# A change to a kernel

A Trainium2 kernel in raw Bass. Each change is traced through the code before it is run; then its result is given, and at the end why.

## The inputs

From the reference program:

~~~python
kernel_name = 'mk_flamingo_gated_d1_seqx_r8_ae8b08'
~~~

The reference program's inputs, by name, type and shape:

~~~text
x: float32 [128, 64, 128]
ctx_1024: float32 [128, 64, 128]
mask_BxS2_ik0: int32 [128, 64]
g_xattn: float32 [1]
g_ffn: float32 [1]
L0_xattn_WQ: float32 [128, 128]
L0_xattn_WK: float32 [128, 128]
L0_xattn_WV: float32 [128, 128]
L0_xattn_WO: float32 [128, 128]
L0_ffn_gate_w: float32 [8, 128]
L0_ffn_gate_b: float32 [8]
L0_ffn_w1: float32 [8, 128, 128]
L0_ffn_b1: float32 [8, 128]
L0_ffn_w3: float32 [8, 128, 128]
L0_ffn_b3: float32 [8, 128]
L0_ffn_w2: float32 [8, 128, 128]
L0_ffn_b2: float32 [8, 128]
L0_ffn_ws1: float32 [256, 128]
L0_ffn_bs1: float32 [256]
L0_ffn_ws3: float32 [256, 128]
L0_ffn_bs3: float32 [256]
L0_ffn_ws2: float32 [128, 256]
L0_ffn_bs2: float32 [128]
~~~

## The kernel

This version passes the check below. Parts that the changes do not touch are left out, as marked.

~~~python
import concourse.bass as bass
from concourse import mybir
from contextlib import ExitStack
BATCH, SEQ, DIM, HEADS = 128, 64, 128, 16
DK = DIM // HEADS
EXPERTS, INTER, TOPK, SHARED = 8, 128, 2, 256
TOKENS = BATCH * SEQ
TILE = 128
TILES = TOKENS // TILE
UT = 2
UNITS = TILES // UT
UTOK = UT * TILE
UB = UTOK // SEQ
HALF = SEQ // 2
NEG = -1.0e30
EPS = 1e-5
SCORE_SCALE = float(DK) ** -0.5
HG = 4
# ... lines 19 to 25 stand in the diff
ETILE = 256
REGION = TOKENS + ETILE
SPARE = EXPERTS * REGION
ETILES = (TOPK * TOKENS // ETILE + EXPERTS - 1 + 1) // 2 * 2
# ... lines 30 to 36 stand in the diff
    def __init__(self, k, first, units):
        self.k, self.first, self.units = k, first, units
        self.last = first + units - 1
        self.tiles = UT * units
        self.place = first % RING
        self.slots = slice(self.place * UT, (self.place + units) * UT)
        assert self.place + units <= RING
def all_groups():
    first, found = 0, []
    for k, units in enumerate(GROUP_UNITS):
# ... lines 47 to 50 left out
GROUPS = all_groups()
GROUP_OF = [g for g in GROUPS for _ in range(g.units)]
ENDING = {g.last: g for g in GROUPS}
def rows_sent(u):
    return 16 * TOPK * UT * (u // RING + 1)
def copies_landed(g):
    return 16 * sum(1 for o in GROUPS if o.place == g.place and o.k <= g.k)
def is_unit(n):
    return 0 <= n < UNITS
class Links:
    def __init__(self, engine, sem):
        self.engine, self.sem, self.count = engine, sem, 0
    def done(self, ins):
        ins.then_inc(self.sem, 1)
        self.count += 1
    def wait(self, apart=False):
        if apart:
            wait_apart(self.engine, (self.sem, self.count))
        else:
            self.engine.wait_ge(self.sem, self.count)
def wait_apart(engine, *waits):
    for s, v in waits:
        engine.wait_ge(s, v)
    engine.nop(nofuse=True)
def spread(ap, axis, n):
    wide = ap.unsqueeze(axis)
    shape = list(wide.shape)
    shape[axis] = n
    return wide.broadcast_to(shape)
def build_program(nc, x, inputs_t, mask, attention_w, shared_w, experts, consts, dest_rows, pad_rows, out):
    f32, bf16, i32, u32 = mybir.dt.float32, mybir.dt.bfloat16, mybir.dt.int32, mybir.dt.uint32
    ALU, ACT, AX = mybir.AluOpType, mybir.ActivationFunctionType, mybir.AxisListType
    routed = nc.dram_tensor("routed_rows", [SPARE + SPARES * ETILE, ROW], f32, kind="Internal").ap()
    results = nc.dram_tensor("expert_results", [TOPK * TOKENS + PADS * ETILE, DIM], f32, kind="Internal").ap()
    ctx = ExitStack()
    with ctx:
        def sb(name, shape, dt=f32):
            return ctx.enter_context(nc.sbuf_tensor(name, shape, dt))
        def sem(name):
            return ctx.enter_context(nc.semaphore(name))
        X = sb("X", [128, TILES, DIM])
        X2T = sb("X2T", [128, TOKENS])
        CST = sb("CST", [128, consts.shape[1]])
        DEST = sb("DEST", [128, TOPK, TILES], i32)
        at = {}
        pos = 0
# ... lines 97 to 103 stand in the diff
        ONES = sb("ONES", [128, 128], bf16)
        BASE = sb("BASE", [128, EXPERTS], bf16)
        TG = sb("TG", [128, 2])
        NM, MASKED = sb("NM", [128, TILES]), sb("MASKED", [128, TILES])
        CARRY = sb("CARRY", [128, EXPERTS], bf16)
        AW = sb("AW", [128, attention_w.shape[1]])
        WQ_IN, WK, WV, WO = (AW[:, i * DIM:(i + 1) * DIM] for i in range(4))
        GW, GB = AW[:, 4 * DIM:4 * DIM + EXPERTS], AW[:, 4 * DIM + EXPERTS:4 * DIM + 2 * EXPERTS]
# ... lines 112 to 116 left out
        BS = SW[:, 2 * SHARED + SHARED // 128 * DIM:2 * SHARED + SHARED // 128 * DIM + 4].rearrange("p (w c) -> p w c", w=2)
# ... lines 118 to 121 left out
        BANKS = ctx.enter_context(nc.psum_tensor("BANKS", [128, 8, 512], f32))
        PS = [BANKS[:, i, :] for i in range(8)]
        with ExitStack() as own:
            def sa(name, shape, dt=f32):
                return own.enter_context(nc.sbuf_tensor(name, shape, dt))
# ... lines 127 to 140 left out
            PT = sa("PT", [128, 4, 512])
# ... lines 142 to 154 left out
            PF = sa("PF", [128, GT, TOPK])
            IDX = sa("IDX", [128, TOPK, RING * UT], i32)
            STAGE = sa("STAGE", [128, TOPK, RING * UT, ROW])
# ... lines 158 to 163 stand in the diff
            scattered = [sem(f"scattered{r}") for r in range(RING)]
            stage_in = [sem(f"stage_in{r}") for r in range(RING)]
            (stat1, stat2, rs_done, qk_ready, qk_out, v_ready, v_out, s_ready, filled, sub_done, exp_done, t_ready, pt_out,
             pv_ready, norm_done, turned, at_out, x2t_out, t1_ready, op_done, lg_done, resid, xn2_done, nl_done, e_done, w_done, oh_done,
             carry_done, idx_done, stage_dest, dve_own, pool_own) = (sem(n) for n in (
                 "stat1", "stat2", "rs_done", "qk_ready", "qk_out", "v_ready", "v_out", "s_ready", "filled", "sub_done", "exp_done",
# ... lines 170 to 182 stand in the diff
            HT = sa("HT", [128, 2, 2, ETILE])
            YB = sa("YB", [128, 2, 2, DIM])
            YW = sa("YW", [128, 2, 2, 2, DIM])
            SGS = sa("SGS", [128, 2, UTOK])
            HS = sa("HS", [128, 2, 2, UTOK])
            ZB = sa("ZB", [128, UT, DIM])
            TX, H, SH, ZP, YP = PS[0], PS[1:3], PS[3:5], PS[5], PS[6:8]
            SH_EARLY = (PS[0:2], PS[2:4])
            tiles_in = [sem(f"tiles_in{b}") for b in range(SLOTS)]
            sent = [sem(f"sent{b}") for b in range(SLOTS)]
            (count_ready, counts_known, meta_done, padded, tx_ready, tx_out, h_ready, sg_done, ht_done, y_ready, yb_done, yw_done,
             sh_ready, sgs_done, hs_done, z_ready, zb_done, x_done) = (sem(n) for n in (
                 "count_ready", "counts_known", "meta_done", "padded", "tx_ready", "tx_out", "h_ready", "sg_done", "ht_done", "y_ready",
# ... lines 196 to 209 stand in the diff
                return slice(u * UT, (u + 1) * UT)
            def slots_of(u):
                g = GROUP_OF[u]
                return range((u - g.first) * UT, (u - g.first + 1) * UT)
            def ring_of(u):
# ... lines 215 to 244 stand in the diff
            def _(sp):
                def load_x(u):
                    sp.dma_start(X[:, tiles_of(u), :], x[:, tiles_of(u), :]).then_inc(x_in[u % 2], 16)
                def load_t(u):
                    sp.dma_start(XCT[:, u % 2, :, :], inputs_t[:, u * 2 * UTOK:(u + 1) * 2 * UTOK]).then_inc(t_in[u % 2], 16)
# ... lines 250 to 256 left out
                def step(n):
# ... lines 258 to 261 left out
                    if is_unit(e):
                        sp.wait_ge(qk_out, e + 1)
                        if e >= 2:
                            sp.wait_ge(s_ready, e - 1)
                        for j in range(HG):
                            sp.dma_start(KB[j::HG, e % 2, j, :], QK[j::HG, 2, :]).then_inc(kb_in[e % 2], 16)
# ... lines 268 to 303 stand in the diff
                pe.wait_ge(consts_in, 16)
                pe.wait_ge(weights_in, 16)
                nc.tensor.matmul(M1[:, 0:DIM], CENTRE, WQ_IN, start=True, stop=True).then_inc(wq_raw, 1)
# ... lines 307 to 323 left out
                def turn(u, p, half):
                    for g in (2 * half, 2 * half + 1):
                        for c in range(2):
                            o = 256 * (g % 2) + 128 * c
                            if p is PH:
                                cols = PH[:, u % 2, g, 128 * c:128 * c + 128]
                            else:
                                cols = PL[:, u % 2, g, 2 * c:2 * c + 2, :]
                            last = nc.tensor.transpose(T[half][:, o:o + 128], cols, ident)
                    last.then_inc(t_ready, 1)
                def p_v(u, t):
                    for hp in range(HEADS // 2):
                        for b in range(UB):
                            q = slice(32 * b, 32 * b + 32)
                            o = 128 * (hp % 4) + 32 * b
                            c = (t * (HEADS // 2) + hp) * VW
                            last = nc.tensor.matmul(M0[q, c:c + VW], PT[:, 2 * (1 - t) + hp // 4, o:o + 32],
# ... lines 341 to 347 stand in the diff
                    for t in range(g.tiles - 1):
                        nc.tensor.matmul(RANKS[:, (t + 1) * EXPERTS:c], ONES[:, :], spread(OHS[:, t, :], 1, g.tiles - 1 - t),
                                         start=False, stop=False)
                    return nc.tensor.matmul(RANKS[:, 0:c], ONES[:, :], spread(CARRY[:, :], 1, g.tiles), start=False, stop=True)
# ... lines 352 to 359 left out
                def inner_ahead(unit):
                    pe.wait_ge(sub_done, 2 * UNITS)
                    pe.wait_ge(x2t_out, unit + 1)
                    pe.wait_ge(shared_in, 16)
                    inner(SH_EARLY[unit], unit)
                def step(n):
# ... lines 366 to 373 left out
                    if is_unit(u):
                        pe.wait_ge(exp_done, 2 * u + 1)
                        if u >= 1:
                            pe.wait_ge(pt_out, 4 * u - 1)
# ... lines 378 to 385 stand in the diff
                        pe.wait_ge(norm_done, w + 1)
                        for t in range(UT):
                            last = nc.tensor.transpose(M0[:, t * TILE:(t + 1) * TILE], A[:, t, :], ident)
                    if is_unit(v):
                        pe.wait_ge(xn2_done, v + 1)
# ... lines 391 to 425 left out
                    if is_unit(v):
                        pe.wait_ge(x2t_out, v + 1)
                        for t in range(UT):
                            last = nc.tensor.matmul(LOGITS[:, t * EXPERTS:(t + 1) * EXPERTS],
# ... lines 430 to 439 stand in the diff
                        pe.wait_ge(qk_out, e + 1)
                        for t in range(UT):
                            last = nc.tensor.matmul(M1[:, t * DIM:(t + 1) * DIM], XCT[:, e % 2, 1, t * TILE:(t + 1) * TILE], WV,
# ... lines 443 to 450 stand in the diff
                            last = nc.tensor.matmul(ZP[:, t * DIM:(t + 1) * DIM], HS[:, par, c, t * TILE:(t + 1) * TILE],
                                                    WS2[:, c, :], start=(c == 0), stop=(c == 1))
                    last.then_inc(z_ready, 1)
# ... lines 454 to 504 left out
            def _(act):
# ... lines 506 to 511 left out
                def copy(dst, src):
                    return nc.scalar.activation(dst, src, ACT.Copy)
                def p_out(u, c):
                    act.wait_ge(t_ready, 4 * u + c + 1)
                    if c == 0 and u >= 1:
                        act.wait_ge(pv_ready, u)
                    copy(PT[:, c, :], T[c % 2][:, :]).then_inc(pt_out, 1)
# ... lines 519 to 523 left out
                def step(n):
# ... lines 525 to 548 left out
                    if is_unit(e):
                        act.wait_ge(v_ready, e + 1)
                        for b in range(2):
                            for j in range(2):
                                copy(VX[SEQ * j:SEQ * j + SEQ, e % VBUFS, :, b, :, DK * j:DK * j + DK],
# ... lines 554 to 572 stand in the diff
                        nc.scalar.activation(SGS[:, c, :], banks[0][:, c * UTOK:(c + 1) * UTOK], ACT.Silu,
                                             bias=BS[:, 0, c:c + 1]).then_inc(sgs_done, 1)
                def early_step(m):
                    if m < EARLY:
# ... lines 577 to 582 stand in the diff
                    if is_step(it, j):
                        for p in range(2):
                            act.wait_ge(h_ready, 2 * n + p + 1)
                            nc.scalar.activation(SG[:, p, :], H[p][:, 0:ETILE], ACT.Silu, bias=WB[:, j % SLOTS, p, 384:385]).then_inc(sg_done, 1)
# ... lines 587 to 599 left out
            def _(dve):
# ... lines 601 to 621 left out
                def statistics(u, st, mv, done):
                    for t in range(UT):
                        last = nc.vector.bn_stats(st[:, t, :], X[:, u * UT + t, :])
                    own_v.done(last)
                    own_v.wait(apart=True)
                    for t in range(UT):
                        last = nc.vector.bn_aggr(mv[:, t, :], st[:, t, :])
                    last.then_inc(done, 1)
                def softmax_shift(i):
                    own_v.done(nc.vector.tensor_reduce(out=MX[:, 1], in_=SCORES[:, :, 1], axis=AX.X, op=ALU.max))
                    own_v.wait()
                    nc.vector.tensor_tensor(PH[:, i % 2].rearrange("p g (h k) -> p g h k", h=HG), SCORES[:, :, 1],
                                            spread(MX[:, 1], 3, SEQ), ALU.subtract).then_inc(sub_done, 1)
                    own_v.done(nc.vector.tensor_reduce(out=MX[:, 0], in_=SCORES[:, :, 0, :, HALF:], axis=AX.X, op=ALU.max))
                    own_v.wait()
                    nc.vector.tensor_tensor(PL[:, i % 2, :, :, 0:HALF], SCORES[:, :, 0, :, HALF:],
# ... lines 638 to 655 stand in the diff
                    own_v.wait()
                    nc.vector.tensor_copy(IDX[:, :, g.slots].rearrange("p s t -> p t s"), PF[:, 0:n, :]).then_inc(idx_done, 1)
                    nc.vector.scalar_tensor_tensor(
                        out=STAGE[:, :, g.slots, DIM].rearrange("p s t -> p t s"), in0=EX[:, 0:n, EXPERTS:], scalar=TG[:, 1:2],
                        in1=spread(RZ[:, 0:n], 2, TOPK), op0=ALU.mult, op1=ALU.mult).then_inc(w_done, 1)
                def choose_tiles(v):
                    slots = slots_of(v)
                    dve.wait_ge(lg_done, v + 1)
                    for s in slots:
                        ins = nc.vector.max(LM[:, s, EXPERTS:], LM[:, s, 0:EXPERTS])
                    own_v.done(ins)
                    own_v.wait()
                    for s in slots:
                        ins = nc.vector.max_index(I8[:, s, :], LM[:, s, EXPERTS:], LM[:, s, 0:EXPERTS])
                    own_v.done(ins)
                def choose(g):
                    n = g.tiles
                    nc.vector.tensor_tensor(NL[:, 0:n, :], LM[:, 0:n, 0:EXPERTS + TOPK],
                                            LM[:, 0:n, EXPERTS:EXPERTS + 1].broadcast_to([128, n, EXPERTS + TOPK]), ALU.subtract
                                            ).then_inc(nl_done, 1)
                    own_v.wait()
                    own_v.done(nc.vector.tensor_tensor(OH[:, 0:n], spread(spread(iota8, 1, TOPK), 1, n),
                                                       spread(I8[:, 0:n, 0:TOPK], 3, EXPERTS), ALU.is_equal))
                    own_v.wait()
                    nc.vector.tensor_tensor(OHS[:, 0:n, :], OH[:, 0:n, 0, :], OH[:, 0:n, 1, :], ALU.add).then_inc(oh_done, 1)
# ... lines 681 to 705 stand in the diff
                    if is_unit(i):
                        dve.wait_ge(s_ready, i + 1)
                        softmax_shift(i)
# ... lines 709 to 728 left out
                        choose_tiles(v)
                    if g:
                        place(g)
# ... lines 732 to 750 stand in the diff
                        dve.wait_ge(sgs_done, 2 * m + c + 1)
                        nc.vector.scalar_tensor_tensor(out=HS[:, par, c, :], in0=banks[1][:, c * UTOK:(c + 1) * UTOK], scalar=BS[:, 1, c:c + 1],
                                                       in1=SGS[:, c, :], op0=ALU.add, op1=ALU.mult).then_inc(hs_done, 1)
# ... lines 754 to 794 left out
            def _(pool):
                own_p = Links(pool, pool_own)
                pool.wait_ge(dest_in, 16)
                pool.wait_ge(setup, SETUP)
                queue = []
                def scatter(g, s, t):
# ... lines 801 to 843 stand in the diff
                    b, turn = slot(j - 1)
                    n = SLOTS * it + j - 1
                    for p in range(2):
# ... lines 847 to 854 left out
        with ExitStack() as own:
# ... lines 856 to 888 left out
            def _(act):
                def body(it, b, first):
                    n = it * NB + b
                    act.wait_ge(out_ready, n + 1)
# ... lines 893 to 899 stand in the diff
    tables = {
        "ident": np.eye(128),
# ... lines 902 to 908 stand in the diff
        "base": (p[:, None] == 0) * np.arange(EXPERTS)[None, :] * REGION,
        "centre": np.eye(DIM) - 1.0 / DIM,
    }
    consts = np.concatenate([tables[n].astype(np.float32) for n, _ in CONST_WIDTHS], axis=1)
    dest = np.arange(TOPK)[None, :, None] * TOKENS + p[:, None, None] * TILES + np.arange(TILES)[None, None, :]
    pad = np.zeros((PADS * ETILE, ROW), np.float32)
# ... lines 915 to 924 left out
    consts, dest, pad = shape_constants(np)
# ... lines 926 to 957 left out
    rows = np.asarray(r.results[0]["out"]).reshape(UB, HALF, UNITS, UT, DIM)
    return np.ascontiguousarray(rows.transpose(2, 0, 3, 1, 4)).reshape(BATCH, SEQ, DIM)
~~~

## The check

Each version is built for the chip and then run in the instruction-level simulator with its race detector on. The run must end, and the outputs must be finite and agree with the reference within bounds. A version can fail by a data race, a semaphore race, a deadlock, NaN or inf, wrong values, a read of memory that it has not written, or a refusal by the build. The simulator fills memory that was never written with NaN and refuses most reads of bytes that still belong to an earlier tile.

## Change 1, to the kernel above

~~~diff
--- before.py
+++ after.py
@@ -19,7 +19,8 @@
 VW = 2 * DK + 2
 VBUFS = 4
 SETUP = 4 + 3 * 4 + 7
-GROUP_UNITS = (4,) * 6 + (2, 2, 1, 1, 1, 1)
+GROUP_UNITS = (4,) * 4 + (2,) * 3 + (1,) * 10
+PER_STEP = 5
 GT = UT * max(GROUP_UNITS)
 RING = 12
 ROW = DIM + 2
@@ -30,7 +31,9 @@
 SPARES = ETILES - TOPK * TOKENS // ETILE
 PADS = EXPERTS + SPARES
 WROW = 3 * INTER + 2 + DIM
-EARLY = 6
+EARLY = 5
+UNSHARED = (0, 1, 5, 9, 13, 17, 21, 25, 29)
+AHEAD = 3
 SLOTS = 8
 CG = 4
 class Group:
@@ -97,7 +100,7 @@
         for name, width in CONST_WIDTHS:
             at[name] = CST[:, pos:pos + width]
             pos += width
-        ident, iota8, tri8, iota_tiles, CENTRE = (at[n] for n in ("ident", "iota8", "tri8", "iota_tiles", "centre"))
+        ident, iota8, tri8, iota_pairs, CENTRE = (at[n] for n in ("ident", "iota8", "tri8", "iota_pairs", "centre"))
         IB = sb("IB", [128, 128], bf16)
         TRI = sb("TRI", [128, HALF], bf16)
         RANK = sb("RANK", [128, 128], bf16)
@@ -158,6 +161,8 @@
             S, T, M0, M1 = PS[0:4], PS[4:6], PS[6], PS[7]
             SCORES = BANKS[:, 0:4, :].rearrange("p g (t h k) -> p g t h k", t=UT, h=HG)
             LOGITS, RANKS = T[1][:, UTOK:UTOK + UT * EXPERTS], T[1][:, UTOK + UT * EXPERTS:UTOK + UT * EXPERTS + GT * EXPERTS]
+            LAST_WO, LAST_LOGITS, LAST_RANKS = (M1, T[1]), T[0][:, 0:UT * EXPERTS], M1[:, UTOK:UTOK + GT * EXPERTS]
+            LAST_COUNT, LAST_XT = T[1][:, 0:EXPERTS], S[3][:, 0:UTOK]
             x_in = [sem("x_in0"), sem("x_in1")]
             t_in = [sem("t_in0"), sem("t_in1")]
             kb_in = [sem("kb_in0"), sem("kb_in1")]
@@ -170,13 +175,13 @@
                  "t_ready", "pt_out", "pv_ready", "norm_done", "turned", "at_out", "x2t_out", "t1_ready", "op_done", "lg_done", "resid",
                  "xn2_done", "nl_done", "e_done", "w_done", "oh_done", "carry_done", "idx_done", "stage_dest",
                  "dve_own", "pool_own"))
-            CI, NTI, NTF = sa("CI", [1, EXPERTS], i32), sa("NTI", [1, EXPERTS], i32), sa("NTF", [1, EXPERTS])
-            UPTO, INC, SKIP = sa("UPTO", [1, EXPERTS, EXPERTS]), sa("INC", [1, EXPERTS]), sa("SKIP", [1, EXPERTS])
-            PAST = sa("PAST", [1, ETILES, EXPERTS])
-            PSKIP = sa("PSKIP", [1, ETILES, EXPERTS])
-            EOF = sa("EOF", [1, ETILES])
-            ROF, RO2 = sa("ROF", [1, ETILES]), sa("RO2", [1, ETILES])
-            META = sa("META", [1, ETILES, 2], i32)
+            a_turned, x_turned, wo_ready, logits_ready, ranks_ready = (sem(n) for n in (
+                "a_turned", "x_turned", "wo_ready", "logits_ready", "ranks_ready"))
+            CI, NTI, NTF = sa("CI", [128, EXPERTS], i32), sa("NTI", [128, EXPERTS], i32), sa("NTF", [128, EXPERTS])
+            UPTO, INC, SKIP = sa("UPTO", [128, EXPERTS, EXPERTS]), sa("INC", [128, EXPERTS]), sa("SKIP", [128, EXPERTS])
+            PAST, PSKIP = sa("PAST", [128, 2, EXPERTS]), sa("PSKIP", [128, 2, EXPERTS])
+            EOF, ROF, RO2 = sa("EOF", [128, 2]), sa("ROF", [128, 2]), sa("RO2", [128, 2])
+            META = sa("META", [128, 2, 2], i32)
             XB = sa("XB", [128, SLOTS, 2, 2, ROW])
             XTB = XCT[:, :, :, :].rearrange("p a b c -> p a (b c)")
             SG = sa("SG", [128, 2, ETILE])
@@ -196,14 +201,17 @@
                  "yb_done", "yw_done", "sh_ready", "sgs_done", "hs_done", "z_ready", "zb_done", "x_done"))
             block = own.enter_context(nc.Block())
             def run(step):
-                for n in range(-2, UNITS + 4):
+                for n in range(-2, UNITS):
                     step(n)
+            END = UNITS - 1
+            LAST = [GROUP_OF[END - 3 + k] for k in range(4)]
+            assert all(g.units == 1 for g in LAST)
             def count(n, first, last):
                 return min(max(n - first + 1, 0), last - first + 1)
             def turns(n):
-                return count(n, 2, UNITS + 2)
+                return count(n, 2, UNITS - 1)
             def t1_uses(n):
-                return count(n, 2, UNITS + 3)
+                return count(n, 2, UNITS - 1)
             def stats_taken(n):
                 return count(n, -1, UNITS + 1)
             def tiles_of(u):
@@ -215,30 +223,27 @@
                 return range(u % RING * UT, u % RING * UT + UT)
             def placing(n):
                 return ENDING.get(n - 4)
+            SP_PADS, ACT_PADS = (0, 2, 4, 6, 7), (1, 3, 5)
             def run_early(step):
                 for m in range(EARLY + 1):
                     step(m)
             STEPS = ETILES // 2
-            OWN = (0, 1, 2, 4, 5, 6)
-            OWN_LAST = (1, 2)
-            TURNS = STEPS // SLOTS
-            assert UNITS - EARLY == TURNS * len(OWN) + len(OWN_LAST) and len(OWN_LAST) <= STEPS % SLOTS
+            SHARED_STEPS = [n for n in range(STEPS) if n not in UNSHARED]
+            assert len(SHARED_STEPS) == UNITS - EARLY
             WITHIN = "the expert's number is capped, and the lists and spare tiles hold every row that follows from the counts"
             def run_b(engine, step):
                 for n in range(-1, STEPS + 1):
                     step(*(divmod(n, SLOTS) if n >= 0 else (0, -1)))
             def is_step(it, j):
-                return (not isinstance(it, int)) or 0 <= SLOTS * it + j < STEPS
-            def own_steps(it):
-                return OWN_LAST if isinstance(it, int) and it == TURNS else OWN
+                return 0 <= SLOTS * it + j < STEPS
             def has_shared(it, j):
-                return j in own_steps(it)
+                return SLOTS * it + j in SHARED_STEPS
+            def shared_unit(it, j):
+                return EARLY + SHARED_STEPS.index(SLOTS * it + j)
             def own_par(it, j):
-                return own_steps(it).index(j) % 2
-            def shared_unit(it, j):
-                return EARLY + len(OWN) * it + own_steps(it).index(j)
+                return shared_unit(it, j) % 2
             def later(it, j, m):
-                return (not isinstance(it, int)) or SLOTS * it + j >= m
+                return SLOTS * it + j >= m
             def slot(j):
                 return j % SLOTS, j // SLOTS
             @block.sync
@@ -268,36 +273,50 @@
                     if is_unit(e + 2):
                         sp.wait_ge(v_ready, e + 1)
                         load_t(e + 2)
-                    if is_unit(w) and w in ENDING:
-                        g = ENDING[w]
-                        sp.wait_ge(xn2_done, w + 1)
-                        sp.dma_start(STAGE[:, 1, g.slots, 0:DIM], STAGE[:, 0, g.slots, 0:DIM]).then_inc(stage_in[g.place], 16)
+                    if w in ENDING:
+                        copy_rows(ENDING[w])
+                def copy_rows(g):
+                    sp.wait_ge(xn2_done, g.last + 1)
+                    sp.dma_start(STAGE[:, 1, g.slots, 0:DIM], STAGE[:, 0, g.slots, 0:DIM]).then_inc(stage_in[g.place], 16)
                 run(step)
+                copy_rows(LAST[2])
+                copy_rows(LAST[3])
                 sp.dma_start(routed[SPARE:, :], pad_rows[EXPERTS * ETILE:, :]).then_inc(padded, 16)
                 sp.wait_ge(counts_known, 1)
-                for e in range(0, EXPERTS, 2):
+                for e in SP_PADS:
                     rows = sp.value_load(CI[0:1, e:e + 1], min_val=0, max_val=TOKENS)
                     sp.dma_start(routed[bass.ds(rows + e * REGION, ETILE), :], pad_rows[e * ETILE:(e + 1) * ETILE, :]).then_inc(padded, 16)
                 sp.wait_ge(pv_ready, UNITS)
                 sp.wait_ge(meta_done, 1)
-                def expert_step(it, j):
-                    if not is_step(it, j):
-                        return
-                    b, turn = slot(j)
-                    if later(it, j, SLOTS):
-                        sp.wait_ge(sent[b], 64 * (it + turn))
-                    _, places = nc.values_load_multi_w_load_instructions(
-                        META[0:1, bass.ds((SLOTS * it + j) * 2, 2), :], engines=[mybir.EngineType.SP], min_val=0,
-                        max_val=SPARE + (SPARES - 1) * ETILE, skip_runtime_bounds_check_because=WITHIN)
+                def places_of(n):
+                    return nc.values_load_multi_w_load_instructions(
+                        META[n:n + 1, :, :], engines=[mybir.EngineType.SP], min_val=0,
+                        max_val=SPARE + (SPARES - 1) * ETILE, skip_runtime_bounds_check_because=WITHIN)[1]
+                def load_weights(b, places):
                     for p in range(2):
                         expert = nc.s_assert_within(places[2 * p + 1], 0, EXPERTS - 1, skip_runtime_bounds_check_because=WITHIN)
                         sp.dma_start(WB[:, b, p, :], experts[bass.ds(expert * 128, 128), :]).then_inc(tiles_in[b], 16)
-                    if not later(it, j, 1):
-                        sp.wait_ge(padded, 16 * (EXPERTS + 1))
-                        for u in range(UNITS - RING, UNITS):
-                            sp.wait_ge(scattered[u % RING], rows_sent(u))
+                def load_rows(b, places):
                     for p in range(2):
                         sp.dma_start(XB[:, b, p, :, :], routed[bass.ds(places[2 * p], ETILE), :].rearrange("(p a) c -> p a c", a=2)).then_inc(tiles_in[b], 16)
+                first_places = [places_of(n) for n in range(AHEAD)]
+                for n in range(AHEAD):
+                    load_weights(n, first_places[n])
+                sp.wait_ge(padded, 16 * (EXPERTS + 1))
+                for u in range(UNITS - RING, UNITS):
+                    sp.wait_ge(scattered[u % RING], rows_sent(u))
+                for n in range(AHEAD):
+                    load_rows(n, first_places[n])
+                def expert_step(it, j):
+                    n = SLOTS * it + j
+                    if not AHEAD <= n < STEPS:
+                        return
+                    b, turn = slot(j)
+                    if n >= SLOTS:
+                        sp.wait_ge(sent[b], 64 * (it + turn))
+                    places = places_of(n)
+                    load_weights(b, places)
+                    load_rows(b, places)
                 run_b(sp, expert_step)
             @block.tensor
             def _(pe):
@@ -341,7 +360,7 @@
                                                     VX[:, u % VBUFS, b // 2, b % 2, hp, :], start=True, stop=True,
                                                     tile_position=(0, 32 * b), skip_group_check=True)
                     return last
-                def ranks(g):
+                def ranks(g, RANKS=RANKS):
                     c = g.tiles * EXPERTS
                     nc.tensor.matmul(RANKS[:, 0:c], RANK[:, :], OHS[:, 0:g.tiles, :], start=True, stop=False)
                     nc.tensor.matmul(RANKS[:, 0:c], ONES[:, :], spread(BASE[:, :], 1, g.tiles), start=False, stop=False)
@@ -378,8 +397,6 @@
                         turn(u, PH, 0)
                     if n >= 3:
                         pe.wait_ge(resid, count(n - 1, 2, UNITS + 1))
-                    if n == UNITS + 3:
-                        pe.wait_ge(lg_done, UNITS)
                     if is_unit(u):
                         turn(u, PH, 1)
                     if is_unit(w):
@@ -430,10 +447,6 @@
                                                     X2T[:, v * UTOK + t * TILE:v * UTOK + (t + 1) * TILE], GW, start=True, stop=True)
                     if g or is_unit(w) or is_unit(v):
                         last.then_inc(t1_ready, 1)
-                    if w == UNITS - 1:
-                        inner_ahead(0)
-                    if v == UNITS - 1:
-                        inner_ahead(1)
                     if is_unit(u):
                         p_v(u, 0).then_inc(pv_ready, 1)
                     if is_unit(e):
@@ -443,8 +456,78 @@
                                                     start=True, stop=True)
                         last.then_inc(v_ready, 1)
                 run(step)
-                pe.wait_ge(carry_done, len(GROUPS))
-                nc.tensor.matmul(M1[:, 0:EXPERTS], ONES[:, :], CARRY[:, :], start=True, stop=True).then_inc(count_ready, 1)
+                def last_ranks(k):
+                    g = LAST[k]
+                    pe.wait_ge(oh_done, g.k + 1)
+                    pe.wait_ge(carry_done, g.k)
+                    ranks(g, LAST_RANKS).then_inc(ranks_ready, 1)
+                def last_turn_a(u):
+                    pe.wait_ge(norm_done, u + 1)
+                    for t in range(UT):
+                        last = nc.tensor.transpose(M0[:, t * TILE:(t + 1) * TILE], A[:, t, :], ident)
+                    last.then_inc(a_turned, 1)
+                def last_turn_x(u):
+                    pe.wait_ge(xn2_done, u + 1)
+                    for t, s in enumerate(ring_of(u)):
+                        last = nc.tensor.transpose(LAST_XT[:, t * TILE:(t + 1) * TILE], STAGE[:, 0, s, 0:DIM], ident)
+                    last.then_inc(x_turned, 1)
+                def last_wo(u):
+                    pe.wait_ge(at_out, u + 1)
+                    for t in range(UT):
+                        last = nc.tensor.matmul(LAST_WO[u - END + 1][:, t * DIM:(t + 1) * DIM], AT[:, t * TILE:(t + 1) * TILE], WO,
+                                                start=True, stop=True)
+                    last.then_inc(wo_ready, 1)
+                def last_logits(u):
+                    pe.wait_ge(x2t_out, u + 1)
+                    for t in range(UT):
+                        last = nc.tensor.matmul(LAST_LOGITS[:, t * EXPERTS:(t + 1) * EXPERTS],
+                                                X2T[:, u * UTOK + t * TILE:u * UTOK + (t + 1) * TILE], GW, start=True, stop=True)
+                    last.then_inc(logits_ready, 1)
+                pe.wait_ge(exp_done, 2 * END + 1)
+                pe.wait_ge(pt_out, 4 * END - 1)
+                turn(END, PH, 0)
+                pe.wait_ge(resid, END - 1)
+                turn(END, PH, 1)
+                pe.wait_ge(v_out, 4 * UNITS)
+                last_ranks(0)
+                last_turn_a(END - 1)
+                pe.wait_ge(sub_done, 2 * UNITS)
+                last_turn_x(END - 2)
+                pe.wait_ge(exp_done, 2 * END + 2)
+                pe.wait_ge(filled, END + 1)
+                for half in range(2):
+                    pe.wait_ge(pt_out, 4 * END + 1 + half)
+                    turn(END, PL, half)
+                pe.wait_ge(op_done, LAST[0].k + 1)
+                last_wo(END - 1)
+                pe.wait_ge(x2t_out, END - 1)
+                pe.wait_ge(pt_out, 4 * END + 2)
+                p_v(END, 1)
+                pe.wait_ge(pt_out, 4 * END + 3)
+                last_logits(END - 2)
+                pe.wait_ge(pt_out, 4 * END + 4)
+                p_v(END, 0).then_inc(pv_ready, 1)
+                pe.wait_ge(resid, END)
+                last_ranks(1)
+                last_turn_a(END)
+                last_wo(END)
+                last_turn_x(END - 1)
+                pe.wait_ge(lg_done, END - 1)
+                last_logits(END - 1)
+                inner_ahead(0)
+                pe.wait_ge(op_done, LAST[1].k + 1)
+                last_ranks(2)
+                pe.wait_ge(x2t_out, END)
+                last_turn_x(END)
+                pe.wait_ge(lg_done, END)
+                last_logits(END)
+                inner_ahead(1)
+                pe.wait_ge(op_done, LAST[2].k + 1)
+                last_ranks(3)
+                pe.wait_ge(resid, UNITS)
+                for t in range(UT):
+                    nc.tensor.matmul(LAST_COUNT, ONES[:, :], OHS[:, t, :], start=(t == 0), stop=False)
+                nc.tensor.matmul(LAST_COUNT, ONES[:, :], CARRY[:, :], start=False, stop=True).then_inc(count_ready, 1)
                 def outer(par):
                     for t in range(UT):
                         for c in range(2):
@@ -554,19 +637,46 @@
                                      M1[SEQ * b:SEQ * b + SEQ, 0:UT * DIM].rearrange("p (t h c) -> p t h c", t=UT, c=2 * DK)
                                      [:, :, :, DK * j:DK * j + DK]).then_inc(v_out, 1)
                     if is_unit(w):
-                        act.wait_ge(rs_done, stats_taken(n))
-                        act.wait_ge(resid, w + 1)
-                        if w >= RING:
-                            act.wait_ge(scattered[w % RING], rows_sent(w - RING))
-                        for t, s in enumerate(ring_of(w)):
-                            ins = nc.scalar.activation(STAGE[:, 0, s, 0:DIM], X[:, w * UT + t, :], ACT.Identity,
-                                                       bias=NB[:, t:t + 1], scale=RS[:, UT + t:UT + t + 1])
-                        ins.then_inc(xn2_done, 1)
+                        normalise(w)
+                def normalise(w):
+                    act.wait_ge(rs_done, stats_taken(w + 2))
+                    act.wait_ge(resid, w + 1)
+                    if w >= RING:
+                        act.wait_ge(scattered[w % RING], rows_sent(w - RING))
+                    for t, s in enumerate(ring_of(w)):
+                        ins = nc.scalar.activation(STAGE[:, 0, s, 0:DIM], X[:, w * UT + t, :], ACT.Identity,
+                                                   bias=NB[:, t:t + 1], scale=RS[:, UT + t:UT + t + 1])
+                    ins.then_inc(xn2_done, 1)
+                def exponents(g):
+                    act.wait_ge(nl_done, g.k + 1)
+                    nc.scalar.activation(EX[:, 0:g.tiles, :], NL[:, 0:g.tiles, :], ACT.Exp).then_inc(e_done, 1)
+                def last_a_out(k):
+                    act.wait_ge(a_turned, k + 1)
+                    copy(AT[:, :], M0[:, 0:UTOK]).then_inc(at_out, 1)
+                def last_x_out(v):
+                    act.wait_ge(x_turned, v - END + 3)
+                    copy(X2T[:, v * UTOK:(v + 1) * UTOK], LAST_XT).then_inc(x2t_out, 1)
                 run(step)
-                act.wait_ge(counts_known, 1)
-                for e in range(1, EXPERTS, 2):
-                    rows = act.value_load(CI[0:1, e:e + 1], min_val=0, max_val=TOKENS)
-                    act.dma_start(routed[bass.ds(rows + e * REGION, ETILE), :], pad_rows[e * ETILE:(e + 1) * ETILE, :]).then_inc(padded, 16)
+                exponents(LAST[0])
+                p_out(END, 0)
+                p_out(END, 1)
+                last_a_out(0)
+                last_x_out(END - 2)
+                p_out(END, 2)
+                p_out(END, 3)
+                normalise(END - 1)
+                exponents(LAST[1])
+                last_a_out(1)
+                last_x_out(END - 1)
+                exponents(LAST[2])
+                normalise(END)
+                last_x_out(END)
+                exponents(LAST[3])
+                def pad():
+                    act.wait_ge(counts_known, 1)
+                    for e in ACT_PADS:
+                        rows = act.value_load(CI[0:1, e:e + 1], min_val=0, max_val=TOKENS)
+                        act.dma_start(routed[bass.ds(rows + e * REGION, ETILE), :], pad_rows[e * ETILE:(e + 1) * ETILE, :]).then_inc(padded, 16)
                 def gate(banks, m):
                     act.wait_ge(sh_ready, m + 1)
                     for c in range(2):
@@ -577,6 +687,8 @@
                         if m >= 1:
                             act.wait_ge(hs_done, 2 * m)
                         gate(SH_EARLY[m % 2], m)
+                    if m == 1:
+                        pad()
                 run_early(early_step)
                 def expert_step(it, j):
                     n = SLOTS * it + j
@@ -638,18 +750,20 @@
                                             spread(MX[:, 0], 3, HALF), ALU.subtract).then_inc(sub_done, 1)
                     nc.vector.tensor_copy(PL[:, i % 2, :, :, HALF:].rearrange("p g h k -> p (g h) k"),
                                           spread(spread(MASKED[:, i * UT:i * UT + 1], 1, HEADS), 3, HALF)).then_inc(filled, 1)
-                def take_indices(g):
+                def take_indices(g, RANKS=RANKS):
                     return nc.vector.tensor_tensor(OP[:, 0:g.tiles], OH[:, 0:g.tiles],
                                                    spread(RANKS[:, 0:g.tiles * EXPERTS].rearrange("p (t e) -> p t e", e=EXPERTS), 2, TOPK),
                                                    ALU.mult)
                 def place(g):
                     n = g.tiles
-                    own_v.done(nc.vector.reduce_sum(CNT[:, :], OH[:, 0:n].rearrange("p t s e -> p e t s"), AX.XY))
+                    if g is not LAST[3]:
+                        own_v.done(nc.vector.reduce_sum(CNT[:, :], OH[:, 0:n].rearrange("p t s e -> p e t s"), AX.XY))
                     dve.wait_ge(e_done, g.k + 1)
                     own_v.done(nc.vector.reduce_sum(Z[:, 0:n], EX[:, 0:n, 0:EXPERTS], AX.X))
                     dve.wait_ge(xn2_done, g.last + 1)
                     own_v.wait()
-                    nc.vector.tensor_tensor(CARRY[:, :], CARRY[:, :], CNT[:, :], ALU.add).then_inc(carry_done, 1)
+                    if g is not LAST[3]:
+                        nc.vector.tensor_tensor(CARRY[:, :], CARRY[:, :], CNT[:, :], ALU.add).then_inc(carry_done, 1)
                     own_v.done(nc.vector.reciprocal(RZ[:, 0:n], Z[:, 0:n]))
                     dve.wait_ge(op_done, g.k + 1)
                     own_v.done(nc.vector.reduce_sum(PF[:, 0:n, :], OP[:, 0:n], AX.X))
@@ -681,25 +795,53 @@
                 def chain(ins):
                     own_v.done(ins)
                     own_v.wait()
-                def count_tiles():
+                def list_tiles():
                     dve.wait_ge(counts_known, 1)
                     chain(nc.vector.tensor_scalar(NTI[:, :], CI[:, :], float(ETILE - 1), None, ALU.add))
                     chain(nc.vector.tensor_scalar(NTI[:, :], NTI[:, :], ETILE.bit_length() - 1, None, ALU.arith_shift_right))
                     chain(nc.vector.tensor_copy(NTF[:, :], NTI[:, :]))
+                    own_v.done(nc.vector.tensor_scalar(SKIP[:, :], NTF[:, :], -float(ETILE), float(REGION), ALU.mult, ALU.add))
                     chain(nc.vector.tensor_tensor(UPTO[:, :, :], spread(NTF[:, :], 1, EXPERTS),
-                                                  tri8[0:1, :].rearrange("p (a b) -> p a b", a=EXPERTS), ALU.mult))
+                                                  tri8.rearrange("p (a b) -> p a b", a=EXPERTS), ALU.mult))
                     chain(nc.vector.reduce_sum(INC[:, :], UPTO[:, :, :], AX.X))
-                    chain(nc.vector.tensor_scalar(SKIP[:, :], NTF[:, :], -float(ETILE), float(REGION), ALU.mult, ALU.add))
-                def find_experts():
-                    chain(nc.vector.tensor_tensor(PAST[:, :, :], spread(iota_tiles[0:1, :], 2, EXPERTS), spread(INC[:, :], 1, ETILES), ALU.is_ge))
-                    chain(nc.vector.tensor_tensor(PSKIP[:, :, :], PAST[:, :, :], spread(SKIP[:, :], 1, ETILES), ALU.mult))
-                def list_tiles():
-                    chain(nc.vector.reduce_sum(EOF[:, :], PAST[:, :, :], AX.X))
+                    chain(nc.vector.tensor_tensor(PAST[:, :, :], spread(iota_pairs, 2, EXPERTS), spread(INC[:, :], 1, 2), ALU.is_ge))
+                    own_v.done(nc.vector.reduce_sum(EOF[:, :], PAST[:, :, :], AX.X))
+                    chain(nc.vector.tensor_tensor(PSKIP[:, :, :], PAST[:, :, :], spread(SKIP[:, :], 1, 2), ALU.mult))
                     chain(nc.vector.reduce_sum(ROF[:, :], PSKIP[:, :, :], AX.X))
-                    chain(nc.vector.scalar_tensor_tensor(out=RO2[:, :], in0=iota_tiles[0:1, :], scalar=float(ETILE), in1=ROF[:, :],
+                    chain(nc.vector.scalar_tensor_tensor(out=RO2[:, :], in0=iota_pairs, scalar=float(ETILE), in1=ROF[:, :],
                                                          op0=ALU.mult, op1=ALU.add))
-                    chain(nc.vector.tensor_copy(META[:, :, 0], RO2[:, :]))
+                    own_v.done(nc.vector.tensor_copy(META[:, :, 0], RO2[:, :]))
+                    own_v.wait()
                     nc.vector.tensor_scalar(META[:, :, 1], EOF[:, :], float(EXPERTS - 1), None, ALU.min).then_inc(meta_done, 1)
+                def normalise_heads(u):
+                    dve.wait_ge(pv_ready, u + 1)
+                    heads = M0[:, 0:UT * 8 * VW].rearrange("p (h c) -> p h c", c=VW)
+                    own_v.done(nc.vector.reciprocal(R[:, :, :], heads[:, :, 2 * DK:VW]))
+                    own_v.wait()
+                    nc.vector.tensor_tensor(
+                        A[:, :, :].rearrange("p t (h j c) -> p (t h) j c", j=2, c=DK),
+                        heads[:, :, 0:2 * DK].rearrange("p h (j c) -> p h j c", j=2), spread(R[:, :, :], 3, DK),
+                        ALU.mult).then_inc(norm_done, 1)
+                def last_place(k):
+                    g = LAST[k]
+                    dve.wait_ge(ranks_ready, k + 1)
+                    take_indices(g, LAST_RANKS).then_inc(op_done, 1)
+                    place(g)
+                def last_residual(w):
+                    dve.wait_ge(wo_ready, w - END + 2)
+                    rows = X[:, tiles_of(w), :]
+                    nc.vector.scalar_tensor_tensor(
+                        out=rows, in0=LAST_WO[w - END + 1][:, 0:UTOK].rearrange("p (t d) -> p t d", t=UT), scalar=TG[:, 0:1],
+                        in1=rows, op0=ALU.mult, op1=ALU.add).then_inc(resid, 1)
+                    wait_apart(dve, (resid, w + 1), (rs_done, stats_taken(w + 1)))
+                    statistics(w, ST2, MV[:, UT:], stat2)
+                def last_choose(v):
+                    dve.wait_ge(logits_ready, v - END + 3)
+                    s = slots_of(v)
+                    nc.vector.tensor_tensor(LM[:, s.start:s.stop, 0:EXPERTS], LAST_LOGITS.rearrange("p (t e) -> p t e", t=UT),
+                                            spread(GB, 1, UT), ALU.add).then_inc(lg_done, 1)
+                    choose_tiles(v)
+                    choose(GROUP_OF[v])
                 def step(n):
                     e, f, i, u, w, v = n + 2, n + 1, n, n - 1, n - 2, n - 3
                     g = placing(n)
@@ -732,19 +874,20 @@
                     if v in ENDING:
                         choose(ENDING[v])
                     if is_unit(u):
-                        dve.wait_ge(pv_ready, u + 1)
-                        heads = M0[:, 0:UT * 8 * VW].rearrange("p (h c) -> p h c", c=VW)
-                        own_v.done(nc.vector.reciprocal(R[:, :, :], heads[:, :, 2 * DK:VW]))
-                        own_v.wait()
-                        nc.vector.tensor_tensor(
-                            A[:, :, :].rearrange("p t (h j c) -> p (t h) j c", j=2, c=DK),
-                            heads[:, :, 0:2 * DK].rearrange("p h (j c) -> p h j c", j=2), spread(R[:, :, :], 3, DK),
-                            ALU.mult).then_inc(norm_done, 1)
+                        normalise_heads(u)
                 run(step)
+                last_place(0)
+                last_residual(END - 1)
+                last_choose(END - 2)
+                normalise_heads(END)
+                last_place(1)
+                last_residual(END)
+                last_choose(END - 1)
+                last_place(2)
+                last_choose(END)
                 dve.wait_ge(count_ready, 1)
-                nc.vector.tensor_copy(CI[:, :], M1[0:1, 0:EXPERTS]).then_inc(counts_known, 1)
-                count_tiles()
-                find_experts()
+                nc.vector.tensor_copy(CI[:, :], LAST_COUNT).then_inc(counts_known, 1)
+                last_place(3)
                 list_tiles()
                 def shared_inner(banks, m, par):
                     for c in range(2):
@@ -801,43 +944,62 @@
                     nc.gpsimd.indirect_dma_start(
                         routed[:, :], bass.IndirectOffsetOnAxis(ap=IDX[:, s, g.slots.start + t:g.slots.start + t + 1], axis=0),
                         STAGE[:, s, g.slots.start + t, :], None).then_inc(scattered[g.place + t // UT], 16)
-                def step(n):
-                    e, f, i, u, w, v = n + 2, n + 1, n, n - 1, n - 2, n - 3
-                    g = placing(n)
-                    if is_unit(f) or is_unit(w):
-                        if is_unit(f):
-                            pool.wait_ge(stat1, f + 1)
+                def set_places(v):
+                    nc.gpsimd.tensor_copy(STAGE[:, :, ring_of(v).start:ring_of(v).stop, DIM + 1].bitcast(i32),
+                                          DEST[:, :, tiles_of(v)]).then_inc(stage_dest, 1)
+                def scale(n):
+                    f, w = n + 1, n - 2
+                    if is_unit(f):
+                        pool.wait_ge(stat1, f + 1)
+                    if is_unit(w):
+                        pool.wait_ge(stat2, w + 1)
+                    own = slice(0 if is_unit(f) else UT, 2 * UT if is_unit(w) else UT)
+                    own_p.done(nc.gpsimd.tensor_tensor(VE[:, own], MV[:, own, 1], EPSV[:, own], ALU.add))
+                    if is_unit(w):
+                        own_p.done(nc.gpsimd.tensor_scalar(NG[:, :], MV[:, UT:, 0], -1.0, None, ALU.mult))
+                        if w >= 1:
+                            pool.wait_ge(xn2_done, w)
+                    own_p.wait()
+                    own_p.done(nc.gpsimd.tensor_tensor(RS[:, own], VE[:, own], HALFNEG[:, own], ALU.pow))
+                    own_p.wait()
+                    if is_unit(w):
+                        ins = nc.gpsimd.tensor_tensor(NB[:, :], NG[:, :], RS[:, UT:], ALU.mult)
+                    if is_unit(f):
                         if is_unit(w):
-                            pool.wait_ge(stat2, w + 1)
-                        own = slice(0 if is_unit(f) else UT, 2 * UT if is_unit(w) else UT)
-                        own_p.done(nc.gpsimd.tensor_tensor(VE[:, own], MV[:, own, 1], EPSV[:, own], ALU.add))
-                        if is_unit(w):
-                            own_p.done(nc.gpsimd.tensor_scalar(NG[:, :], MV[:, UT:, 0], -1.0, None, ALU.mult))
-                            if w >= 1:
-                                pool.wait_ge(xn2_done, w)
-                        own_p.wait()
-                        own_p.done(nc.gpsimd.tensor_tensor(RS[:, own], VE[:, own], HALFNEG[:, own], ALU.pow))
-                        own_p.wait()
-                        if is_unit(w):
-                            ins = nc.gpsimd.tensor_tensor(NB[:, :], NG[:, :], RS[:, UT:], ALU.mult)
-                        if is_unit(f):
-                            if is_unit(w):
-                                own_p.done(ins)
-                            if f >= 2:
-                                pool.wait_ge(exp_done, 2 * f - 2)
-                            ins = nc.gpsimd.tensor_tensor(RQ[:, f % 2, :], RS[:, 0:UT], NM[:, tiles_of(f)], ALU.mult)
-                        ins.then_inc(rs_done, 1)
-                    if g:
-                        pool.wait_ge(xn2_done, g.last + 1)
-                        nc.gpsimd.tensor_copy(STAGE[:, :, g.slots, DIM + 1].bitcast(i32),
-                                              DEST[:, :, g.first * UT:g.first * UT + g.tiles]).then_inc(stage_dest, 1)
-                        queue.extend((g, s, t) for t in range(g.tiles) for s in range(TOPK))
-                    for _ in range(min(len(queue), 4 if n < UNITS - 5 else 6)):
+                            own_p.done(ins)
+                        if f >= 2:
+                            pool.wait_ge(exp_done, 2 * f - 2)
+                        ins = nc.gpsimd.tensor_tensor(RQ[:, f % 2, :], RS[:, 0:UT], NM[:, tiles_of(f)], ALU.mult)
+                    ins.then_inc(rs_done, 1)
+                    if is_unit(w - 1):
+                        set_places(w - 1)
+                def add_group(g):
+                    queue.extend((g, s, t) for t in range(g.tiles) for s in range(TOPK))
+                def send(count):
+                    for _ in range(min(len(queue), count)):
                         o, s, t = queue.pop(0)
                         if (s, t) == (0, 0):
-                            wait_apart(pool, (stage_dest, o.k + 1), (stage_in[o.place], copies_landed(o)), (w_done, o.k + 1), (idx_done, o.k + 1))
+                            wait_apart(pool, (stage_dest, o.last + 1), (stage_in[o.place], copies_landed(o)), (w_done, o.k + 1), (idx_done, o.k + 1))
                         scatter(o, s, t)
+                def step(n):
+                    if is_unit(n + 1) or is_unit(n - 2):
+                        scale(n)
+                    if placing(n):
+                        add_group(placing(n))
+                    send(PER_STEP)
                 run(step)
+                add_group(LAST[0])
+                send(len(queue))
+                scale(UNITS)
+                add_group(LAST[1])
+                send(2)
+                scale(UNITS + 1)
+                send(2)
+                pool.wait_ge(xn2_done, UNITS)
+                set_places(END)
+                add_group(LAST[2])
+                add_group(LAST[3])
+                send(len(queue))
                 def expert_step(it, j):
                     if not later(it, j, 1):
                         return
@@ -893,7 +1055,7 @@
                     act.dma_start(out[:, bass.ds(n * CG, CG), :], X[:, bass.ds(n * CG, CG), :]).then_inc(stored, 16)
                 run_c(act, body)
                 act.wait_ge(stored, 16 * CSTEPS)
-CONST_WIDTHS = (("ident", 128), ("same_place", 128), ("iota8", EXPERTS), ("tri8", EXPERTS * EXPERTS), ("iota_tiles", ETILES), ("tri", HALF), ("rank", 128),
+CONST_WIDTHS = (("ident", 128), ("same_place", 128), ("iota8", EXPERTS), ("tri8", EXPERTS * EXPERTS), ("iota_pairs", 2), ("tri", HALF), ("rank", 128),
                 ("ones", 128), ("base", EXPERTS), ("centre", DIM))
 def shape_constants(np):
     p = np.arange(128)
@@ -902,7 +1064,7 @@
         "same_place": p[:, None] % HALF == p[None, :] % HALF,
         "iota8": np.tile(np.arange(EXPERTS), (128, 1)),
         "tri8": np.tile((np.arange(EXPERTS)[None, :] <= np.arange(EXPERTS)[:, None]).reshape(1, -1), (128, 1)),
-        "iota_tiles": np.tile(np.arange(ETILES), (128, 1)),
+        "iota_pairs": 2 * p[:, None] + np.arange(2)[None, :],
         "tri": np.where(np.arange(HALF)[None, :] > p[:, None] % HALF, NEG, 0.0),
         "rank": p[:, None] < p[None, :],
         "ones": np.ones((128, 128)),
~~~

### Trace

1. Hunks in order.
- Constants: `GROUP_UNITS` is 4×4, 3×2, 10×1; `PER_STEP`, `EARLY = 5`, `UNSHARED`, `AHEAD = 3`.
- `iota_tiles` becomes `iota_pairs`.
- PSUM names: `LAST_WO` (banks 7, 5), `LAST_LOGITS` (4), `LAST_RANKS` (7), `LAST_COUNT` (5), `LAST_XT` (3).
- Five new semaphores; `CI`..`META` now span 128 partitions.
- `run` ends at n=31; `turns` and `t1_uses` are capped there; shared steps come from a list.
- SP: `copy_rows`, split pads, three steps loaded ahead. PE, ACT, DVE and Pool: unrolled tails. `set_places` runs per unit.

2. Constants. UNITS=32, and 16+6+10=32. Group starts are 0,4,8,12,16,18,20,22..31; places mod 12 are 0,4,8,0,4,6,8,10,11,0..7, and place+units never exceeds 12. There are 17 groups, and LAST is k=13..16, units 28..31, one unit each. ETILES=72 and STEPS=36; nine unshared steps leave 27 = 32−5, so the assert holds.

3. Does the shortened loop leave work undone? At n=31, e and f are past the end, i=31, u=30, w=29, v=28, and placing gives unit 27. The tails must supply turn and p_v for 31, A turns for 30 and 31, residuals 30 and 31, X turns and logits 29..31, and places 28..31. All are called. `turned` and `t1_ready` rise for n=2..31, matching the caps.

4. PE tail, banks 4 and 5. `turn(END, PH, 0)` waits `pt_out` 123, so c=2 of unit 30 has left bank 4. Bank 5 waits `resid` 30. The DVE lines ordering ranks, logits and residual reads within a step are left out; the old loop used this same residual count. The PL turns wait 125 and 126. Logits(29) enter bank 4 after 127, and WO(31) enters bank 5 after 128. Later logits wait `lg_done` 30 and 31. The count enters bank 5 after `resid` 32. Every visible reader is covered.

5. Bank 7. V copies end at `v_out` 128, then ranks(0). WO(30) waits `op_done` 14; ranks(1) waits `resid` 31; ranks(2) and ranks(3) wait `op_done` 15 and 16. Each rank chain closes with `stop=True` before another start, so no open group loses its written-bits, the hazard the Trainium skill's "PSUM — Partial Sum Buffer" page describes.

6. Banks 6 and 3. A(30) waits `norm_done` 31; p_v(31,1) follows `last_wo`'s `at_out` 31; A(31) waits 32. Bank 3 is first reused after `sub_done` 64, the last score subtraction. X turns 30 and 31 follow `x2t_out` 30 and 31. Does `inner_ahead(1)`, in banks 2 and 3, overwrite unit 31's turned rows? `last_logits(END)` before it waits `x2t_out` 32, so the copy has finished.

7. Deadlock, taken as a chain. `exponents(LAST[0])` needs the loop's `nl_done` 14. ACT then does p_out 0 and 1, A copy 30 and X copy 29; PE produces these as PH turns, A turn and X turn. PE's PL turns need `pt_out` 125 and 126, already given. DVE place(0) needs ranks 1 and `e_done` 14. Residual(30) needs WO(30) and `rs_done` 33; Pool increments once for n=−1..31, which is 33.

8. Continuing: Pool's first tail send needs `w_done` 14 from place(0), then scale(32) needs `stat2` 31 and `xn2_done` 30. It gives `rs_done` 34, freeing normalise(30), `exponents(LAST[1])` and A copy 31. Place(1) gives `w_done` 15, freeing send(2). Residual(31) needs WO(31) and `rs_done` 34; scale(33) gives 35 for normalise(31). Logits(30) permit choose(30), which gives `nl_done` 16, needed before normalise(31). PE does not wait for normalise(31) before supplying them. Place(2), choose(31) and ranks(3) follow. No cycle.

9. Are carried buffers overwritten early? `last_place` waits `ranks_ready`, so PE has read OHS and CARRY before CARRY changes or the next choose runs. Place(k) waits `e_done` before NL is rewritten. A is rewritten after `pv_ready` 32, behind PE's A turn of 30. AT is rewritten after A turn 31, behind WO(30).

10. Counts. `LAST[3]` skips its CARRY update; the count adds OHS of both its tiles to CARRY, with ranks(3) having waited `carry_done` 16. No visible wait asks for 17; the old one is removed. The all-ones stationary operand gives every partition the totals, so the 128-row `CI` copy reads written data.

11. `set_places(v)`. In scale, `xn2_done` w equals v+1, and normalise(v) waited for the scatter 12 units earlier, so columns DIM+1 are free. The scatter asks `o.last + 1`: unit 28 needs 29, given by scale(31). The tail sets 29, 30 and 31. Five sends per step exceed four rows queued per unit, so ring slots drain before reuse.

12. META. Partition p has tiles 2p and 2p+1; `META[n:n+1]` gives row, expert, row, expert, the old order. `own_v.wait()` uses the total count, so SKIP and EOF are covered by the following chain. Partitions past 35 give finite unused values. Twelve loaded values are live at once; the Trainium skill does not say how many registers SP has.

13. SP. Pads number 1+5+3=9, matching `16 * (EXPERTS + 1)`. The row loads wait for them and for all scatters. ACT's `pad()` at m=1 follows `hs_done` 2, which DVE gives without needing pads. Steps 0..2 need no `sent`; step 8 waits 64. Whether `WB` aliases anything is not printed; `pv_ready` and `meta_done` still precede all loads.

14. Shared steps. Unit 5 has parity 1 after early unit 4 with parity 0, so alternation holds. Step 35 is now shared; the flush runs n=36, enough for a one-step delay as `run_early` has. The expert-body lines are left out. Bank 5 is next written by `outer`; if it waits on HS, that follows the CI copy in DVE order. `j−1` at a turn boundary works arithmetically.

15. Weighing: no visible line fails. The riskiest new access is `LAST_XT` in bank 3, closed by `sub_done` 64 and the `x2t_out` waits. Residual risk is in the unprinted expert body and SP registers. The forecast is a pass.

Verdict before the run: it passes the check (chance of passing: 80 in 100).

### Result

The version passed the check. It also gave the right result on a Trainium2 chip.

## Why change 1 passed

A near version failed with a data race:

~~~text
PsumBankConflict: PSUM bank conflict (core 0): Activation READ(BANKS) and the earlier PE WRITE(BANKS) both use PSUM bank 6, partitions 0-31, and nothing orders them: the earlier instruction is PE instruction #4095 and engine Activation is only synchronized with PE instructions through #4093.
Prior Instruction I-6521 :  PE Matmult out=[dt.float32@BANKS_set+3456:[[4096, 128], [1, 128]]] in=[dt.float32@CST_set:[[754, 128], [1, 128]], dt.float32@STAGE_set+1430:[[6240, 128], [1, 128]]] start_tensor_calc=True stop_tensor_calc=True is_transpose=True tile_size=(128, 128) tile_position=(0, 0)  update:S[x_turned]++1
[cut]
~~~

From that version to this one:

~~~diff
--- before.py
+++ after.py
@@ -163,5 +163,5 @@
             LOGITS, RANKS = T[1][:, UTOK:UTOK + UT * EXPERTS], T[1][:, UTOK + UT * EXPERTS:UTOK + UT * EXPERTS + GT * EXPERTS]
             LAST_WO, LAST_LOGITS, LAST_RANKS = (M1, T[1]), T[0][:, 0:UT * EXPERTS], M1[:, UTOK:UTOK + GT * EXPERTS]
-            LAST_COUNT = T[1][:, 0:EXPERTS]
+            LAST_COUNT, LAST_XT = T[1][:, 0:EXPERTS], S[3][:, 0:UTOK]
             x_in = [sem("x_in0"), sem("x_in1")]
             t_in = [sem("t_in0"), sem("t_in1")]
@@ -470,5 +470,5 @@
                     pe.wait_ge(xn2_done, u + 1)
                     for t, s in enumerate(ring_of(u)):
-                        last = nc.tensor.transpose(M0[:, UTOK + t * TILE:UTOK + (t + 1) * TILE], STAGE[:, 0, s, 0:DIM], ident)
+                        last = nc.tensor.transpose(LAST_XT[:, t * TILE:(t + 1) * TILE], STAGE[:, 0, s, 0:DIM], ident)
                     last.then_inc(x_turned, 1)
                 def last_wo(u):
@@ -492,4 +492,5 @@
                 last_ranks(0)
                 last_turn_a(END - 1)
+                pe.wait_ge(sub_done, 2 * UNITS)
                 last_turn_x(END - 2)
                 pe.wait_ge(exp_done, 2 * END + 2)
@@ -655,5 +656,5 @@
                 def last_x_out(v):
                     act.wait_ge(x_turned, v - END + 3)
-                    copy(X2T[:, v * UTOK:(v + 1) * UTOK], M0[:, UTOK:2 * UTOK]).then_inc(x2t_out, 1)
+                    copy(X2T[:, v * UTOK:(v + 1) * UTOK], LAST_XT).then_inc(x2t_out, 1)
                 run(step)
                 exponents(LAST[0])
~~~

The easiest place to break the new tail is the PSUM bank used for turning the last rows. `last_turn_a(END - 1)` raises `a_turned`, ACT then copies `M0[:, 0:UTOK]` out of bank 6, and PE goes straight on to `last_turn_x(END - 2)` with no wait for that copy.

In the near version those transposes also wrote `M0`, at columns from `UTOK`. The message shows it: offset 3456 is bank 6 plus 384, and the STAGE offset 1430 is slot 11, so this is tile 1 of unit 29. Activation is synchronised only through PE #4093, while the write is #4095. That fits the copy in `last_a_out(0)` as the reader, which reads bank 6 and waits for the A turn and not for `x_turned`, though the printed part of the message does not show the reader's own line.

The columns are disjoint, but the rule, from the message and from the Trainium skill's "PSUM — Partial Sum Buffer" page, goes by bank and quadrant. `LAST_XT` in `S[3]` puts the turn in bank 3 and the A copy keeps bank 6.

Bank 3 held scores that DVE reads, so `pe.wait_ge(sub_done, 2 * UNITS)` comes first. Later X turns follow `x2t_out` 30 and 31, and `inner_ahead(1)`, which may write bank 3, follows `x2t_out` 32. Dropping that `sub_done` wait was not run.

The trace in hindsight. The forecast was right. Step 6 decided it: it placed the X turns in bank 3, gave `sub_done` 64 as the guard for the last score reads, and checked the reuse by `x2t_out` 30, 31 and 32. It did not spell out that ACT's A copy runs beside the X turn, which is what the separate bank protects. Step 4 rested on left-out DVE lines, step 13 on the unprinted `WB`, and step 14 on the left-out expert body. The pass, with the right chip result, settles step 12's doubt about twelve loaded values on SP, and shows no fault from the unprinted lines in these runs.

To carry over. When a hand-unrolled tail lets PE run on after a transpose whose signal lets another engine copy it out, with no wait for that copy, check that PE's next output lies in another PSUM bank or at least another quadrant, not merely in other columns, and that the last readers there have been waited for.
